# A change to a kernel

A Trainium2 kernel in Tile. Each change is traced through the code before it is run; then its result is given, and at the end why.

## The kernel

This version passes the check below.

~~~python
from contextlib import ExitStack
import concourse.bass as bass
import concourse.tile as tile
from concourse import mybir
from concourse.masks import make_identity, make_upper_triangular
from concourse._compat import with_exitstack
F32 = mybir.dt.float32
I32 = mybir.dt.int32
U32 = mybir.dt.uint32
AF = mybir.ActivationFunctionType
ALU = mybir.AluOpType
AX = mybir.AxisListType
PSUM = bass.MemoryType.PSUM
DRAM = bass.MemoryType.DRAM
P = 128
LN_EPS = 1e-5
NORM_EPS = 1e-6
@with_exitstack
def linear_attention_then_moe(
    ctx: ExitStack,
    tc: tile.TileContext,
    x: bass.AP,
    wqT: bass.AP,
    bq: bass.AP,
    wkT: bass.AP,
    bk: bass.AP,
    wvT: bass.AP,
    bv: bass.AP,
    woT: bass.AP,
    wgT: bass.AP,
    wgu: bass.AP,
    w2r: bass.AP,
    out: bass.AP,
):
    nc = tc.nc
    NT, HID = x.shape
    B = 2
    S = NT // B
    H = wqT.shape[1] // P
    KVW = wkT.shape[1]
    KVH = KVW // P
    GR = H // KVH
    C = HID // P
    E = wgT.shape[1]
    K = 8
    F2 = wgu.shape[1] // C
    F = F2 // 2
    FC = w2r.shape[1] // HID
    FR = F - P
    NR = 3
    NTILE = NT // P
    TB = 512
    NS = TB // P
    NBLK = S // TB
    CAP = NT
    BS = P
    LB = CAP // BS
    SNAP = 6
    N1 = 48
    assert N1 <= (SNAP * TB * K - E * (BS - 1)) // BS and N1 % 2 == 0
    NB = (NT * K + E * (BS - 1)) // BS
    NP1 = N1 // 2
    NP2 = (NB - N1 + 1) // 2
    GP2 = 60
    assert NP2 % GP2 == 0 and 2 * GP2 <= P
    dram = ctx.enter_context(tc.tile_pool(name="dram", bufs=1, space=DRAM))
    x1_d = dram.tile([NT, HID], F32, name="x1_d")
    xn_d = dram.tile([NT + P, HID], F32, name="xn_d")
    acc_d = [dram.tile([NT + P, HID], F32, name=f"acc_d{s}") for s in range(2)]
    nr_d = dram.tile([B * NBLK, KVH, GR * TB], F32, name="nr_d")
    list_d = dram.tile([E * CAP + BS, 2], F32, name="list_d")
    const = ctx.enter_context(tc.tile_pool(name="const", bufs=1))
    ident = const.tile([P, P], F32, name="ident")
    make_identity(nc, ident)
    tri = const.tile([P, P], F32, name="tri")
    make_upper_triangular(nc, tri, 1.0, diag=False)
    ones = const.tile([P, P], F32, name="ones")
    nc.vector.memset(ones, 1.0)
    eps_t = const.tile([P, 1], F32, name="eps_t")
    nc.vector.memset(eps_t, LN_EPS)
    def iota(name, shape, pattern, cm):
        with tc.tile_pool(name="tmp_" + name, bufs=1) as tmp:
            ti = tmp.tile(shape, I32, name=name + "_i")
            nc.gpsimd.iota(ti, pattern, base=0, channel_multiplier=cm)
            tf = const.tile(shape, F32, name=name)
            nc.vector.tensor_copy(tf, ti)
        return tf
    tok = iota("tok", [P, NTILE], [[P, NTILE]], 1)
    eidx = iota("eidx", [P, E], [[1, E]], 0)
    ebase = iota("ebase", [P, E], [[CAP, E]], 0)
    pidx = iota("pidx", [P, 1], [[0, 1]], 1)
    gcol = iota("gcol", [P, NP2 // GP2], [[GP2, NP2 // GP2]], 0)
    thr = iota("thr", [P, LB], [[BS, LB]], 0)
    route = ctx.enter_context(tc.tile_pool(name="route", bufs=1))
    rio = ctx.enter_context(tc.tile_pool(name="rio", bufs=2))
    rn = ctx.enter_context(tc.tile_pool(name="rn", bufs=3))
    x1p = ctx.enter_context(tc.tile_pool(name="x1p", bufs=NS + 1))
    sm = ctx.enter_context(tc.tile_pool(name="sm", bufs=3))
    cy = ctx.enter_context(tc.tile_pool(name="cy", bufs=2))
    ps_r = ctx.enter_context(tc.tile_pool(name="ps_r", bufs=1, space=PSUM))
    wg_sb = route.tile([P, C, E], F32, name="wg_sb")
    cnt1 = route.tile([P, E], F32, name="cnt1")
    def transpose_rows(psum, dst, src):
        pt = psum.tile([P, C, P], F32, tag="pt", name="pt")
        for c in range(C):
            nc.tensor.transpose(pt[:, c, :], src[:, c * P : (c + 1) * P], ident)
        nc.vector.tensor_copy(dst, pt)
    def ln_stats(pool, src):
        st = pool.tile([P, 6], F32, tag="st", name="st")
        nc.vector.bn_stats(st, src)
        mv = pool.tile([P, 2], F32, tag="mv", name="mv")
        nc.vector.bn_aggr(mv, st)
        rs = pool.tile([P, 1], F32, tag="rs", name="rs")
        nc.scalar.activation(rs, mv[:, 1:2], AF.Sqrt, bias=eps_t)
        nc.vector.reciprocal(rs, rs)
        return mv, rs
    carry = [None]
    def route_tile(i, xn):
        xnT = rn.tile([P, C, P], F32, tag="rn", name="xnT")
        transpose_rows(ps_r, xnT, xn)
        pl = ps_r.tile([P, E], F32, tag="pt", name="pl")
        for c in range(C):
            nc.tensor.matmul(pl, xnT[:, c, :], wg_sb[:, c, :], start=(c == 0), stop=(c == C - 1))
        nmx = sm.tile([P, 1], F32, tag="nmx", name="nmx")
        nc.vector.tensor_reduce(nmx, pl, AX.X, ALU.max, negate=True)
        sc = sm.tile([P, E], F32, tag="sc", name="sc")
        ssum = sm.tile([P, 1], F32, tag="ssum", name="ssum")
        nc.scalar.activation(sc, pl, AF.Exp, bias=nmx, accum_out=ssum)
        nc.vector.reciprocal(ssum, ssum)
        nc.vector.tensor_scalar_mul(sc, sc, ssum)
        top = sm.tile([P, K], F32, tag="top", name="top")
        nc.vector.max(top, sc)
        ti = sm.tile([P, K], U32, tag="ti", name="ti")
        nc.vector.max_index(ti, top, sc)
        e8 = sm.tile([P, K], F32, tag="e8", name="e8")
        nc.vector.tensor_copy(e8, ti)
        mk = sm.tile([P, E], F32, tag="mk", name="mk")
        nc.vector.match_replace(mk, top, sc, -1.0)
        nc.vector.tensor_single_scalar(mk, mk, 0.0, ALU.is_lt)
        pr = ps_r.tile([P, 2, E], F32, tag="pt", name="pr")
        nc.tensor.matmul(pr[:, 0, :], tri, mk, start=True, stop=True)
        nc.tensor.matmul(pr[:, 1, :], ones, mk, start=True, stop=True)
        tsum = sm.tile([P, 1], F32, tag="tsum", name="tsum")
        nc.vector.tensor_reduce(tsum, top, AX.X, ALU.add)
        nc.vector.reciprocal(tsum, tsum)
        tw = sm.tile([P, K, 2], F32, tag="tw", name="tw")
        nc.vector.tensor_copy(tw[:, :, 0], tok[:, i : i + 1].to_broadcast([P, K]))
        nc.vector.tensor_scalar_mul(tw[:, :, 1], top, tsum)
        before = ebase if carry[0] is None else carry[0]
        pos = sm.tile([P, E], F32, tag="pos", name="pos")
        nc.vector.tensor_add(pos, before, pr[:, 0, :])
        after = cy.tile([P, E], F32, tag="carry", name="after")
        nc.vector.tensor_add(after, before, pr[:, 1, :])
        carry[0] = after
        oh = sm.tile([P, K, E], F32, tag="oh", name="oh", bufs=2)
        nc.vector.tensor_tensor(
            oh,
            eidx.unsqueeze(1).to_broadcast([P, K, E]),
            e8.unsqueeze(2).to_broadcast([P, K, E]),
            ALU.is_equal,
        )
        nc.vector.tensor_mul(oh, oh, pos.unsqueeze(1).to_broadcast([P, K, E]))
        pos8 = sm.tile([P, K], F32, tag="pos8", name="pos8")
        nc.vector.tensor_reduce(pos8, oh, AX.X, ALU.add)
        pi = sm.tile([P, K], I32, tag="pi", name="pi")
        nc.vector.tensor_copy(pi, pos8)
        for k in range(K):
            nc.gpsimd.indirect_dma_start(
                out=list_d[:, :],
                out_offset=bass.IndirectOffsetOnAxis(ap=pi[:, k : k + 1], axis=0),
                in_=tw[:, k, :],
                in_offset=None,
            )
    def finish_tile(i, x1):
        rows = slice(i * P, (i + 1) * P)
        xr = rio.tile([P, HID], F32, tag="xr", name="xr")
        nc.sync.dma_start(xr, x[rows, :])
        nc.vector.tensor_add(x1, x1, xr)
        nc.sync.dma_start(x1_d[rows, :], x1)
        mv, rs = ln_stats(sm, x1)
        xn = rn.tile([P, HID], F32, tag="rn", name="xn")
        nc.vector.tensor_scalar(xn, x1, mv[:, 0:1], rs, ALU.subtract, ALU.mult)
        nc.sync.dma_start(xn_d[rows, :], xn)
        route_tile(i, xn)
    waiting = []
    def finish_next():
        if waiting:
            finish_tile(*waiting.pop(0))
    def blocks_of(pool, name, counts, shift):
        ge = rn.tile([P, E, LB // 2], F32, tag="rn", name="ge")
        nb = pool.tile([P, E, 2], F32, name=name + "_2")
        src = pool.tile([P, E], F32, name=name + "_c")
        nc.vector.tensor_scalar_add(src, counts, -float(shift))
        for o in range(2):
            ls = slice(o * LB // 2, (o + 1) * LB // 2)
            nc.vector.tensor_tensor(
                ge,
                src.unsqueeze(2).to_broadcast([P, E, LB // 2]),
                thr[:, ls].unsqueeze(1).to_broadcast([P, E, LB // 2]),
                ALU.is_gt,
            )
            nc.vector.tensor_reduce(nb[:, :, o], ge, AX.X, ALU.add)
        n = pool.tile([P, E], F32, name=name)
        nc.vector.tensor_add(n, nb[:, :, 0], nb[:, :, 1])
        return n
    def running_sum(pool, name, v):
        o = pool.tile([P, E], F32, name=name)
        nc.vector.tensor_tensor_scan(o, ones[:, :E], v, 0.0, ALU.mult, ALU.add)
        return o
    def plan_round(pool, nblk, offs, npair, gp, fixed, later=()):
        ng = npair // gp
        n2 = 2 * gp
        t = lambda name, w=ng: pool.tile([P, w], F32, name=name)
        incl = running_sum(pool, "incl", nblk)
        total = incl[:, E - 1 : E]
        half = t("half", 1)
        if fixed:
            assert fixed % 2 == 0
            nc.vector.memset(half, fixed / 2.0)
        else:
            evens = t("evens", npair)
            ev_i = rn.tile([P, npair], I32, tag="rn", name="ev_i")
            nc.gpsimd.iota(ev_i, [[2, npair]], base=0, channel_multiplier=0)
            nc.vector.tensor_copy(evens, ev_i)
            nc.vector.tensor_tensor(evens, evens, total.to_broadcast([P, npair]), ALU.is_lt)
            nc.vector.tensor_reduce(half, evens, AX.X, ALU.add)
        sec = t("sec", 1)
        nc.vector.tensor_single_scalar(sec, pidx, float(gp), ALU.is_ge)
        pin = t("pin", 1)
        nc.vector.scalar_tensor_tensor(pin, sec, -float(gp), pidx, ALU.mult, ALU.add)
        pair = t("pair")
        nc.vector.tensor_scalar(pair, gcol[:, :ng], pin, None, ALU.add)
        first = t("first", 1)
        nc.vector.tensor_mul(first, sec, half)
        blk = t("blk")
        nc.vector.tensor_scalar(blk, pair, first, None, ALU.add)
        def expert_of(name, b):
            le = pool.tile([P, ng, E], F32, name="le_" + name)
            nc.vector.tensor_tensor(
                le,
                incl.unsqueeze(1).to_broadcast([P, ng, E]),
                b.unsqueeze(2).to_broadcast([P, ng, E]),
                ALU.is_le,
            )
            ex = t("ex_" + name)
            nc.vector.tensor_reduce(ex, le, AX.X, ALU.add)
            nc.vector.tensor_scalar_min(ex, ex, float(E - 1))
            return le, ex
        le, ej = expert_of("j", blk)
        nc.vector.tensor_mul(le, le, nblk.unsqueeze(1).to_broadcast([P, ng, E]))
        lj = t("lj")
        nc.vector.tensor_reduce(lj, le, AX.X, ALU.add)
        nc.vector.tensor_sub(lj, blk, lj)
        if offs is not None:
            nc.vector.tensor_tensor(
                le,
                eidx.unsqueeze(1).to_broadcast([P, ng, E]),
                ej.unsqueeze(2).to_broadcast([P, ng, E]),
                ALU.is_equal,
            )
            nc.vector.tensor_mul(le, le, offs.unsqueeze(1).to_broadcast([P, ng, E]))
            oj = t("oj")
            nc.vector.tensor_reduce(oj, le, AX.X, ALU.add)
            nc.vector.tensor_add(lj, lj, oj)
        nc.vector.tensor_scalar_min(lj, lj, float(LB - 1))
        row = t("row")
        nc.vector.scalar_tensor_tensor(row, ej, float(LB), lj, ALU.mult, ALU.add)
        if not fixed:
            end = t("end", 1)
            nc.vector.tensor_sub(end, total, half)
            nc.vector.tensor_mul(end, end, sec)
            nc.vector.tensor_add(end, end, half)
            valid = t("valid")
            nc.vector.tensor_scalar(valid, blk, end, None, ALU.is_lt)
            nc.vector.tensor_scalar_add(row, row, -float(E * LB))
            nc.vector.tensor_mul(row, row, valid)
            nc.vector.tensor_scalar_add(row, row, float(E * LB))
        row_i = pool.tile([P, ng], I32, name="row_i")
        nc.vector.tensor_copy(row_i, row)
        blk2 = t("blk2")
        nc.vector.tensor_scalar_add(blk2, blk, -float(NR))
        _, e2 = expert_of("2", blk2)
        keep = t("keep")
        nc.vector.tensor_tensor(keep, ej, e2, ALU.is_equal)
        old = t("old")
        nc.vector.tensor_single_scalar(old, pair, float(NR), ALU.is_ge)
        nc.vector.tensor_mul(keep, keep, old)
        ew = t("ew")
        nc.vector.scalar_tensor_tensor(ew, keep, float(E), ej, ALU.mult, ALU.add)
        tid = pool.tile([P, ng, n2], I32, name="tid")
        wt = pool.tile([P, ng, n2], F32, name="wt")
        load = pool.tile([1, ng, n2], I32, name="load")
        lists = list_d.rearrange("(r f) o -> r (f o)", f=BS)
        order = ExitStack()
        for ins in later:
            order.enter_context(tc.issue_after(ins.ins))
        for g in range(ng):
            bl = rn.tile([P, BS, 2], F32, tag="rn", name="bl")
            nc.gpsimd.indirect_dma_start(
                out=bl[:n2].rearrange("p f o -> p (f o)"),
                out_offset=None,
                in_=lists,
                in_offset=bass.IndirectOffsetOnAxis(ap=row_i[:n2, g : g + 1], axis=0),
            )
            bt = rn.tile([P, 3, BS], F32, tag="rn", name="bt")
            nc.vector.tensor_copy(bt[:n2, :2, :], bl[:n2].rearrange("p f o -> p o f"))
            nc.vector.tensor_copy(bt[:n2, 2, :], ew[:n2, g : g + 1].to_broadcast([n2, P]))
            pt = ps_r.tile([P, 3, P], F32, tag="pt", name="pid")
            for o in range(3):
                nc.tensor.transpose(pt[:, o, :n2], bt[:n2, o, :], ident[:n2, :n2])
            nc.vector.tensor_copy(tid[:, g, :], pt[:, 0, :n2])
            nc.vector.tensor_copy(wt[:, g, :], pt[:, 1, :n2])
            nc.vector.tensor_copy(load[:, g, :], pt[:1, 2, :n2])
        order.close()
        return tid, wt, load
    with ExitStack() as actx:
        wts = actx.enter_context(tc.tile_pool(name="wts", bufs=1))
        xlp = actx.enter_context(tc.tile_pool(name="xlp", bufs=NBLK))
        mp = actx.enter_context(tc.tile_pool(name="mp", bufs=H))
        kva = actx.enter_context(tc.tile_pool(name="kva", bufs=1))
        sqp = actx.enter_context(tc.tile_pool(name="sqp", bufs=2 * GR + 2))
        nbp = actx.enter_context(tc.tile_pool(name="nbp", bufs=4))
        io = actx.enter_context(tc.tile_pool(name="io", bufs=5))
        lnp = actx.enter_context(tc.tile_pool(name="lnp", bufs=C))
        wk2 = actx.enter_context(tc.tile_pool(name="wk2", bufs=2))
        ps_acc = actx.enter_context(tc.tile_pool(name="ps_acc", bufs=NS, space=PSUM))
        ps_mm = actx.enter_context(tc.tile_pool(name="ps_mm", bufs=2, space=PSUM))
        ps_t = actx.enter_context(tc.tile_pool(name="ps_t", bufs=1, space=PSUM))
        wk_sb = wts.tile([P, C, KVW], F32, name="wk_sb")
        wv_sb = wts.tile([P, C, KVW], F32, name="wv_sb")
        wq_sb = wts.tile([P, C, H * P], F32, name="wq_sb")
        bk_sb = wts.tile([P, KVW], F32, name="bk_sb")
        bv_sb = wts.tile([P, KVH], F32, name="bv_sb")
        bq1_sb = wts.tile([P, H], F32, name="bq1_sb")
        nbq_sb = wts.tile([P, H], F32, name="nbq_sb")
        def load_key_weights():
            for c in range(C):
                nc.scalar.dma_start(wk_sb[:, c, :], wkT[c * P : (c + 1) * P, :])
            nc.scalar.dma_start(bk_sb, bk.to_broadcast([P, KVW]))
        def clear_lists():
            empty = lnp.tile([P, BS, 2], F32, tag="ln", name="empty")
            nc.vector.memset(empty, 0.0)
            slot = lnp.tile([P, BS], I32, tag="ln", name="slot")
            nc.gpsimd.iota(slot, [[1, BS]], base=NT, channel_multiplier=0)
            nc.vector.tensor_copy(empty[:, :, 0], slot)
            nz = E * CAP // (P * BS)
            nc.sync.dma_start(
                list_d[: E * CAP, :].rearrange("(p n f) o -> p n (f o)", p=P, n=nz),
                empty.rearrange("p f o -> p (f o)").unsqueeze(1).to_broadcast([P, nz, 2 * BS]),
            )
            nc.sync.dma_start(
                list_d[E * CAP :, :].rearrange("(p f) o -> p (f o)", p=1),
                empty[:1].rearrange("p f o -> p (f o)"),
            )
        def clear_accumulators(t):
            zero = x1p.tile([P, HID], F32, tag="x1", name="zero")
            nc.vector.memset(zero, 0.0)
            if t == 0:
                nc.sync.dma_start(xn_d[NT:, :], zero)
            n0, n1 = (NTILE + 1) * t // NBLK, (NTILE + 1) * (t + 1) // NBLK
            for d in acc_d:
                nc.sync.dma_start(
                    d[n0 * P : n1 * P, :].rearrange("(n p) f -> p n f", p=P),
                    zero.unsqueeze(1).to_broadcast([P, n1 - n0, HID]),
                )
        def load_other_weights(t):
            if t == 0:
                nc.scalar.dma_start(wv_sb, wvT.rearrange("(c p) n -> p c n", p=P))
                with nc.allow_non_contiguous_dma(reason="bias of the values, a column a head"):
                    nc.scalar.dma_start(bv_sb, bv.rearrange("o (g e) -> e (o g)", e=P))
            nc.scalar.dma_start(wq_sb[:, t, :], wqT[t * P : (t + 1) * P, :])
            if t == NBLK - 1:
                nc.scalar.dma_start(bq1_sb, bq)
                nc.vector.tensor_scalar_mul(nbq_sb, bq1_sb, -1.0)
                nc.vector.tensor_scalar_add(bq1_sb, bq1_sb, 1.0)
                nc.scalar.dma_start(wg_sb, wgT.rearrange("(c p) n -> p c n", p=P))
        assert C == NBLK
        def kv_block(b, t, gt, sks):
            r0 = b * S + t * TB
            xlT = xlp.tile([P, C, TB], F32, tag="xlT", name="xlT")
            for s in range(NS):
                xb = io.tile([P, HID], F32, tag="io", name="xb")
                ld = nc.sync.dma_start(xb, x[r0 + s * P : r0 + (s + 1) * P, :])
                mv, rs = ln_stats(sm, xb)
                xl = lnp.tile([P, HID], F32, tag="ln", name="xl")
                nc.vector.tensor_scalar(xl, xb, mv[:, 0:1], rs, ALU.subtract, ALU.mult)
                transpose_rows(ps_t, xlT[:, :, s * P : (s + 1) * P], xl)
                pk = ps_mm.tile([P, KVW], F32, tag="mm", name="pk")
                for c in range(C):
                    nc.tensor.matmul(pk, xlT[:, c, s * P : (s + 1) * P], wk_sb[:, c, :],
                                     start=(c == 0), stop=(c == C - 1))
                kt = wk2.tile([P, KVW], F32, tag="tmp", name="kt")
                nc.vector.tensor_add(kt, pk, bk_sb)
                ke = wk2.tile([P, KVW], F32, tag="qe", name="ke")
                nc.scalar.activation(ke, kt, AF.Relu, scale=-1.0)
                ex = nc.scalar.activation(ke, ke, AF.Exp, scale=-1.0)
                sk = wk2.tile([P, KVW], F32, tag="sk", name="sk")
                nc.vector.scalar_tensor_tensor(sk, kt, 0.0, ke, ALU.max, ALU.add)
                begin, end = t == 0 and s == 0, t == NBLK - 1 and s == NS - 1
                for c in range(C):
                    nc.tensor.matmul(gt[c], xl[:, c * P : (c + 1) * P], sk, start=begin, stop=end)
                if begin:
                    nc.gpsimd.tensor_copy(sks, sk)
                else:
                    nc.gpsimd.tensor_add(sks, sks, sk)
            return xlT, ld.ins, ex.ins
        def finish_kv(gt, sks):
            acc = kva.tile([P, KVH, 2, P], F32, tag="acc", name="kvacc")
            gs_sb = []
            for c in range(C):
                gc = lnp.tile([P, KVW], F32, tag="ln", name="gc")
                if c % 2:
                    nc.vector.tensor_copy(gc, gt[c])
                else:
                    nc.scalar.copy(gc, gt[c])
                gs_sb.append(gc)
            pr = ps_mm.tile([P, KVW], F32, tag="mm", name="pr")
            nc.tensor.matmul(pr, ones, sks, start=True, stop=True)
            ksr = wk2.tile([P, KVW], F32, tag="tmp", name="ksr")
            nc.scalar.copy(ksr, pr)
            pc = ps_mm.tile([P, KVH, P], F32, tag="mm", name="pc")
            for g in range(KVH):
                nc.tensor.matmul(pc[:, g, :], sks[:, g * P : (g + 1) * P], ones, start=True, stop=True)
            nc.vector.tensor_copy(acc[:, :, 1, :], pc)
            for g in range(KVH):
                gs = slice(g * P, (g + 1) * P)
                pg = ps_mm.tile([P, P], F32, tag="mm", name="pg")
                for c in range(C):
                    nc.tensor.matmul(pg, wv_sb[:, c, gs], gs_sb[c][:, gs],
                                     start=(c == 0), stop=(c == C - 1))
                nc.vector.scalar_tensor_tensor(acc[:, g, 0, :], ksr[:, gs], bv_sb[:, g : g + 1], pg,
                                               ALU.mult, ALU.add)
            return acc
        def fold_wo(acc):
            ms = []
            for h in range(H):
                wo = io.tile([P, HID], F32, tag="io", name="wo")
                nc.sync.dma_start(wo, woT[h * P : (h + 1) * P, :])
                pm = ps_mm.tile([P, HID], F32, tag="mm", name="pm")
                nc.tensor.matmul(pm, acc[:, h // GR, 0, :], wo, start=True, stop=True)
                m = mp.tile([P, HID], F32, tag="m", name="m")
                nc.scalar.copy(m, pm)
                ms.append(m)
            return ms
        def attn_block(b, t, xlT, ksum, ms):
            pa = [ps_acc.tile([P, HID], F32, tag="acc", name=f"acc{s}") for s in range(NS)]
            sq, sqn = {}, {}
            def stage_q(h):
                pq = ps_mm.tile([P, TB], F32, tag="mm", name="pq")
                for c in range(C):
                    nc.tensor.matmul(pq, wq_sb[:, c, h * P : (h + 1) * P], xlT[:, c, :],
                                     start=(c == 0), stop=(c == C - 1))
                qe = wk2.tile([P, TB], F32, tag="qe", name="qe")
                nc.scalar.activation(qe, pq, AF.Relu, bias=nbq_sb[:, h : h + 1], scale=-1.0)
                nc.scalar.activation(qe, qe, AF.Exp, scale=-1.0)
                sq[h] = sqp.tile([P, TB], F32, tag="sq", name="sq")
                nc.vector.scalar_tensor_tensor(sq[h], pq, bq1_sb[:, h : h + 1], qe, ALU.add, ALU.max)
            def stage_n(g):
                pn = ps_mm.tile([P, TB], F32, tag="mm", name="pn")
                w = P // GR
                for j in range(GR):
                    nc.tensor.matmul(pn[j * w : (j + 1) * w, :], ksum[:, g, 1, :w], sq[g * GR + j],
                                     start=True, stop=True)
                nr = wk2.tile([P, TB], F32, tag="tmp", name="nr")
                nc.vector.tensor_scalar_add(nr, pn, NORM_EPS)
                nc.vector.reciprocal(nr, nr)
                rows = nr_d[b * NBLK + t, g : g + 1, :]
                nc.sync.dma_start(rows.rearrange("o (j f) -> (o j) f", j=GR), nr[::w, :])
                for j in range(GR):
                    nb = nbp.tile([P, TB], F32, tag="nb", name="nb")
                    nc.sync.dma_start(nb, rows[:, j * TB : (j + 1) * TB].to_broadcast([P, TB]))
                    h = g * GR + j
                    sqn[h] = sq.pop(h)
                    nc.vector.tensor_mul(sqn[h], sqn[h], nb)
            def stage_o(h):
                a = sqn.pop(h)
                for s in range(NS):
                    nc.tensor.matmul(pa[s], a[:, s * P : (s + 1) * P], ms[h],
                                     start=(h == 0), stop=(h == H - 1))
            for h in range(H + 2 * GR):
                if h < H:
                    stage_q(h)
                if h < H and h % GR == GR - 1:
                    stage_n(h // GR)
                if h >= 2 * GR:
                    stage_o(h - 2 * GR)
                if h % GR == GR - 1:
                    finish_next()
            for s in range(NS):
                mv, rs = ln_stats(sm, pa[s])
                x1 = x1p.tile([P, HID], F32, tag="x1", name="x1")
                nc.vector.tensor_scalar(x1, pa[s], mv[:, 0:1], rs, ALU.subtract, ALU.mult)
                waiting.append(((b * S + t * TB) // P + s, x1))
        def key_state():
            gt = [ps_acc.tile([P, KVW], F32, tag="acc", name=f"gt{c}") for c in range(C)]
            return gt, kva.tile([P, KVW], F32, tag="sks", name="sks")
        load_key_weights()
        keys = key_state()
        xls = []
        for t in range(NBLK):
            xlT, ld, ex = kv_block(0, t, *keys)
            xls.append(xlT)
            with tc.issue_after(ld), tc.issue_after(ex):
                if t == 0:
                    clear_lists()
                clear_accumulators(t)
                load_other_weights(t)
        for b in range(B):
            acc = finish_kv(*keys)
            ms = fold_wo(acc)
            for t in range(NBLK):
                attn_block(b, t, xls[t], acc, ms)
                if b * NBLK + t == SNAP:
                    nc.vector.tensor_sub(cnt1, carry[0], ebase)
                    full = blocks_of(route, "full", cnt1, BS - 1)
                    upto = running_sum(route, "upto", full)
                    f1 = route.tile([P, E], F32, name="f1")
                    nc.vector.tensor_sub(f1, full, upto)
                    nc.vector.tensor_scalar(f1, f1, float(N1), 0.0, ALU.add, ALU.max)
                    nc.vector.tensor_tensor(f1, f1, full, ALU.min)
                    round1 = plan_round(route, f1, None, NP1, NP1, N1)
            if b + 1 < B:
                keys = key_state()
                xls = []
                for t in range(NBLK):
                    xls.append(kv_block(b + 1, t, *keys)[0])
                    finish_next()
    for _ in range(NS):
        finish_next()
    assert not waiting
    with ExitStack() as mctx:
        plan = mctx.enter_context(tc.tile_pool(name="plan", bufs=1))
        x1_sb = plan.tile([P, NTILE, HID], F32, name="x1_sb")
        pairs = ExitStack()
        wp = pairs.enter_context(tc.tile_pool(name="wp", bufs=1))
        xg_p = pairs.enter_context(tc.tile_pool(name="xg_p", bufs=4))
        hp = pairs.enter_context(tc.tile_pool(name="hp", bufs=3))
        ps_a = pairs.enter_context(tc.tile_pool(name="ps_a", bufs=2, space=PSUM))
        def weights(shape, name):
            return [[wp.tile(shape, F32, name=f"{name}{s}{r}") for r in range(NR)] for s in range(2)]
        w1b = weights([P, C * F2], "w1t")
        w2b = weights([P, 2, HID], "w2t")
        w2v = w2r.rearrange("r (c h) -> (r c) h", c=FC)
        pairs.enter_context(tc.manual_schedule(engines={mybir.EngineType.SP}))
        def run_pair(r, cols, tid, wt, load, xsrc):
            hh = hp.tile([P, 2, F], F32, tag="hh", name="hh")
            for s, c0 in enumerate(cols):
                w1t, w2t = w1b[s][r], w2b[s][r]
                ld = nc.sync.value_load(load[:, c0 : c0 + 1], min_val=0, max_val=2 * E - 1)
                ex = ld & (E - 1)
                skip = {"cond": ld < E, "bounds_check": "skip_entire_dma"}
                nc.sync.dma_start(w1t, wgu[bass.ds(ex * P, P), :], **skip)
                nc.sync.dma_start(w2t[:, 0, :], w2v[bass.ds(ex * F + s * FR, P), :], **skip)
                nc.sync.dma_start(w2t[s * FR : (s + 1) * FR, 1, :],
                                  w2v[bass.ds(ex * F + (1 - s) * P, FR), :], **skip)
                xg = xg_p.tile([P, HID], F32, tag="xg", name="xg")
                nc.gpsimd.indirect_dma_start(
                    out=xg, out_offset=None, in_=xsrc,
                    in_offset=bass.IndirectOffsetOnAxis(ap=tid[:, c0 : c0 + 1], axis=0),
                )
                px = ps_a.tile([P, C, P], F32, tag="xt", name="px")
                for c in range(C):
                    nc.tensor.transpose(px[:, c, :], xg[:, c * P : (c + 1) * P], ident)
                xgT = hp.tile([P, C, P], F32, tag="xgT", name="xgT")
                nc.vector.tensor_copy(xgT, px)
                pgu = ps_a.tile([P, F2], F32, tag="gu", name="pgu")
                for c in range(C):
                    nc.tensor.matmul(pgu, xgT[:, c, :], w1t[:, c * F2 : (c + 1) * F2],
                                     start=(c == 0), stop=(c == C - 1))
                hs = hp.tile([P, F], F32, tag="hs", name="hs")
                nc.scalar.activation(hs, pgu[:, :F], AF.Silu)
                nc.vector.tensor_mul(
                    hh[:, s, :].rearrange("p (k c) -> p c k", c=FC),
                    hs.rearrange("p (c k) -> p c k", c=FC),
                    pgu[:, F:].rearrange("p (c k) -> p c k", c=FC),
                )
            hf = hh.rearrange("p s f -> p (s f)")
            ph = ps_a.tile([P, 3, P], F32, tag="ht", name="ph", bufs=1)
            for c in range(3):
                nc.tensor.transpose(ph[:, c, :], hf[:, c * P : (c + 1) * P], ident)
            hT = hp.tile([P, 3, P], F32, tag="hT", name="hT")
            nc.vector.tensor_copy(hT, ph)
            py = [ps_a.tile([P, HID], F32, tag="y", name=f"py{s}") for s in range(2)]
            for s in range(2):
                nc.tensor.matmul(py[s], hT[:, 2 * s, :], w2b[s][r][:, 0, :],
                                 start=True, stop=False)
            for s in range(2):
                rows = slice(s * FR, (s + 1) * FR)
                mm = nc.tensor.matmul(py[s], hT[rows, 1, :], w2b[s][r][rows, 1, :],
                                      start=False, stop=True)
            for s, c0 in enumerate(cols):
                ysb = hp.tile([P, HID], F32, tag="ysb", name="ysb")
                nc.scalar.activation(ysb, py[s], AF.Copy, scale=wt[:, c0 : c0 + 1])
                sc = nc.gpsimd.indirect_dma_start(
                    out=acc_d[s][:, :],
                    out_offset=bass.IndirectOffsetOnAxis(ap=tid[:, c0 : c0 + 1], axis=0),
                    in_=ysb, in_offset=None, compute_op=ALU.add,
                )
            return mm, sc
        done = []
        for i in range(NP1):
            done.append(run_pair(i % NR, (i, NP1 + i), *(a[:, 0, :] for a in round1), xn_d[: SNAP * TB, :]))
        cnt = plan.tile([P, E], F32, name="cnt")
        nc.vector.tensor_sub(cnt, carry[0], ebase)
        nblk = blocks_of(plan, "nblk", cnt, 0)
        nc.vector.tensor_sub(nblk, nblk, f1)
        round2 = plan_round(plan, nblk, f1, NP2, GP2, None, done[2 * NP1 // 3])
        for i in range(NP2):
            g, jj = divmod(i, GP2)
            if i % 3 == 0 and i // 3 < NTILE:
                t = i // 3
                nc.sync.dma_start(x1_sb[:, t, :], x1_d[t * P : (t + 1) * P, :])
            run_pair((NP1 + i) % NR, (jj, GP2 + jj), *(a[:, g, :] for a in round2), xn_d[:, :])
        pairs.close()
        fin = mctx.enter_context(tc.tile_pool(name="fin", bufs=3))
        for i in range(0, NTILE, 2):
            rows = slice(i * P, (i + 2) * P)
            aa = fin.tile([P, 2, HID], F32, tag="aa", name="aa")
            nc.sync.dma_start(aa, acc_d[0][rows, :].rearrange("(n p) f -> p n f", p=P))
            ab = fin.tile([P, 2, HID], F32, tag="ab", name="ab")
            nc.sync.dma_start(ab, acc_d[1][rows, :].rearrange("(n p) f -> p n f", p=P))
            nc.vector.tensor_add(aa, aa, ab)
            mv = fin.tile([P, 2, 2], F32, tag="mv", name="mv2")
            for n in range(2):
                st = fin.tile([P, 6], F32, tag="st", name="st2")
                nc.vector.bn_stats(st, aa[:, n, :])
                nc.vector.bn_aggr(mv[:, n, :], st)
            rs = fin.tile([P, 2], F32, tag="rs", name="rs2")
            nc.scalar.activation(rs, mv[:, :, 1], AF.Sqrt, bias=eps_t)
            nc.vector.reciprocal(rs, rs)
            nm = fin.tile([P, 2], F32, tag="nm", name="nm")
            nc.vector.scalar_tensor_tensor(nm, mv[:, :, 0], -1.0, rs, ALU.mult, ALU.mult)
            for n in range(2):
                nc.scalar.activation(ab[:, n, :], aa[:, n, :], AF.Identity,
                                     bias=nm[:, n : n + 1], scale=rs[:, n : n + 1])
                nc.gpsimd.tensor_add(ab[:, n, :], ab[:, n, :], x1_sb[:, i + n, :])
            nc.scalar.dma_start(out[rows, :].rearrange("(n p) f -> p n f", p=P), ab)
def kernel(**inputs):
    import numpy as np
    import concourse.bacc as bacc
    from concourse.bass_utils import run_bass_kernel_spmd
    a = {n: np.asarray(v) for n, v in inputs.items()}
    hs = a["L0_attn_hidden_states"]
    b, s, hid = hs.shape
    w1, v1, w2 = a["L0_ffn_w1"], a["L0_ffn_v1"], a["L0_ffn_w2"]
    e, _, f = w1.shape
    d, fp = 128, 96
    c, fc = hid // d, f // fp
    w1v1 = np.concatenate([w1.reshape(e, c, d, f), v1.reshape(e, c, d, f)], axis=3)
    laid = {
        "x": hs.reshape(b * s, hid),
        "wqT": a["L0_attn_Wq"].T,
        "bq": a["L0_attn_bq"].reshape(-1, d).T,
        "wkT": a["L0_attn_Wk"].T,
        "bk": a["L0_attn_bk"].reshape(1, -1),
        "wvT": a["L0_attn_Wv"].T,
        "bv": a["L0_attn_bv"].reshape(1, -1),
        "woT": a["L0_attn_Wo"].T,
        "wgT": a["L0_ffn_wg"].T,
        "wgu": w1v1.transpose(0, 2, 1, 3).reshape(e * d, c * 2 * f),
        "w2r": w2.reshape(e, fc, fp, hid).transpose(0, 2, 1, 3).reshape(e * fp, fc * hid),
    }
    nc = bacc.Bacc("TRN2", target_bir_lowering=False, num_devices=1)
    arrays, args = {}, []
    for name, v in laid.items():
        v = np.ascontiguousarray(v)
        arrays[f"in_{name}_dram"] = v
        args.append(nc.dram_tensor(f"in_{name}_dram", v.shape, mybir.dt.from_np(v.dtype), kind="ExternalInput").ap())
    args.append(nc.dram_tensor("out_0_dram", (b * s, hid), F32, kind="ExternalOutput").ap())
    with tile.TileContext(nc) as tc:
        linear_attention_then_moe(tc, *args)
    r = run_bass_kernel_spmd(nc, [arrays], core_ids=[0])
    return r.results[0]["out_0_dram"].reshape(b, s, hid)
~~~

## The check

Each version is built for the chip and then run in the instruction-level simulator with its race detector on. The run must end, and the outputs must be finite and agree with the reference within bounds. A version can fail by a data race, a semaphore race, a deadlock, NaN or inf, wrong values, a read of memory that it has not written, or a refusal by the build. The simulator fills memory that was never written with NaN and refuses most reads of bytes that still belong to an earlier tile. Tile gives a tile its slot at its first write; tiles of one tag take their slots in the order in which the code first writes them, while other ready work may be reordered; a deadlock over slots is found when the kernel is built.

## Change 1, to the kernel above

~~~diff
--- before.py
+++ after.py
@@ -63,6 +63,8 @@
     NP2 = (NB - N1 + 1) // 2
     GP2 = 60
     assert NP2 % GP2 == 0 and 2 * GP2 <= P
+    PARTS = [(NT * K // BS - N1) // 2, 8, 2, 2, 2, 2]
+    assert sum(PARTS) == NP2
     dram = ctx.enter_context(tc.tile_pool(name="dram", bufs=1, space=DRAM))
     x1_d = dram.tile([NT, HID], F32, name="x1_d")
     xn_d = dram.tile([NT + P, HID], F32, name="xn_d")
@@ -312,7 +314,7 @@
             nc.vector.tensor_copy(wt[:, g, :], pt[:, 1, :n2])
             nc.vector.tensor_copy(load[:, g, :], pt[:1, 2, :n2])
         order.close()
-        return tid, wt, load
+        return tid, wt, load, half
     with ExitStack() as actx:
         wts = actx.enter_context(tc.tile_pool(name="wts", bufs=1))
         xlp = actx.enter_context(tc.tile_pool(name="xlp", bufs=NBLK))
@@ -542,8 +544,8 @@
         w2b = weights([P, 2, HID], "w2t")
         w2v = w2r.rearrange("r (c h) -> (r c) h", c=FC)
         pairs.enter_context(tc.manual_schedule(engines={mybir.EngineType.SP}))
-        def run_pair(r, cols, tid, wt, load, xsrc):
-            hh = hp.tile([P, 2, F], F32, tag="hh", name="hh")
+        def prepare(r, cols, tid, wt, load, xsrc):
+            xgTs = []
             for s, c0 in enumerate(cols):
                 w1t, w2t = w1b[s][r], w2b[s][r]
                 ld = nc.sync.value_load(load[:, c0 : c0 + 1], min_val=0, max_val=2 * E - 1)
@@ -561,8 +563,14 @@
                 px = ps_a.tile([P, C, P], F32, tag="xt", name="px")
                 for c in range(C):
                     nc.tensor.transpose(px[:, c, :], xg[:, c * P : (c + 1) * P], ident)
-                xgT = hp.tile([P, C, P], F32, tag="xgT", name="xgT")
+                xgT = hp.tile([P, C, P], F32, tag="xgT", name="xgT", bufs=6)
                 nc.vector.tensor_copy(xgT, px)
+                xgTs.append(xgT)
+            return xgTs
+        def run_pair(r, cols, tid, wt, load, xgTs):
+            hh = hp.tile([P, 2, F], F32, tag="hh", name="hh")
+            for s, xgT in enumerate(xgTs):
+                w1t = w1b[s][r]
                 pgu = ps_a.tile([P, F2], F32, tag="gu", name="pgu")
                 for c in range(C):
                     nc.tensor.matmul(pgu, xgT[:, c, :], w1t[:, c * F2 : (c + 1) * F2],
@@ -599,20 +607,36 @@
             return mm, sc
         done = []
         for i in range(NP1):
-            done.append(run_pair(i % NR, (i, NP1 + i), *(a[:, 0, :] for a in round1), xn_d[: SNAP * TB, :]))
+            pair = (i % NR, (i, NP1 + i), *(a[:, 0, :] for a in round1[:3]))
+            done.append(run_pair(*pair, prepare(*pair, xn_d[: SNAP * TB, :])))
         cnt = plan.tile([P, E], F32, name="cnt")
         nc.vector.tensor_sub(cnt, carry[0], ebase)
         nblk = blocks_of(plan, "nblk", cnt, 0)
         nc.vector.tensor_sub(nblk, nblk, f1)
         round2 = plan_round(plan, nblk, f1, NP2, GP2, None, done[2 * NP1 // 3])
-        for i in range(NP2):
+        np2 = plan.tile([P, 1], I32, name="np2")
+        nc.vector.tensor_copy(np2, round2[3])
+        np2 = nc.values_load(np2[:1, :], min_val=0, max_val=NP2)
+        def pair2(i):
             g, jj = divmod(i, GP2)
-            if i % 3 == 0 and i // 3 < NTILE:
-                t = i // 3
-                nc.sync.dma_start(x1_sb[:, t, :], x1_d[t * P : (t + 1) * P, :])
-            run_pair((NP1 + i) % NR, (jj, GP2 + jj), *(a[:, g, :] for a in round2), xn_d[:, :])
+            return (NP1 + i) % NR, (jj, GP2 + jj), *(a[:, g, :] for a in round2[:3])
+        def second_round(i0, n, ready, more):
+            for i in range(i0, i0 + n):
+                if i % 3 == 0 and i // 3 < NTILE:
+                    t = i // 3
+                    nc.sync.dma_start(x1_sb[:, t, :], x1_d[t * P : (t + 1) * P, :])
+                now = ready or prepare(*pair2(i), xn_d[:, :])
+                ready = prepare(*pair2(i + 1), xn_d[:, :]) if more or i + 1 < i0 + n else None
+                run_pair(*pair2(i), now)
+            return ready
+        ready = second_round(0, PARTS[0], None, True)
+        with ExitStack() as asked:
+            for k in range(1, len(PARTS)):
+                i0 = sum(PARTS[:k])
+                asked.enter_context(tc.If(np2 > i0))
+                ready = second_round(i0, PARTS[k], ready, False)
         pairs.close()
-        fin = mctx.enter_context(tc.tile_pool(name="fin", bufs=3))
+        fin = mctx.enter_context(tc.tile_pool(name="fin", bufs=7))
         for i in range(0, NTILE, 2):
             rows = slice(i * P, (i + 2) * P)
             aa = fin.tile([P, 2, HID], F32, tag="aa", name="aa")
~~~

### Trace

1. The diff, hunk by hunk.
- Hunk 1 adds `PARTS` and `assert sum(PARTS) == NP2`. No buffers.
- Hunk 2 makes `plan_round` also return `half` (pool `route` for round 1, pool `plan` for round 2).
- Hunk 3 splits `prepare` out of `run_pair`: `value_load`, three weight DMAs into `w1b[s][r]` and `w2b[s][r]`, the gather into tag `xg`.
- Hunk 4 gives tag `xgT` 6 slots instead of 3 and moves `hh` and the `pgu` matmuls into the new `run_pair`.
- Hunk 5 adds the I32 tile `np2` and a `values_load`, prefetches pair i+1 before pair i, nests five `tc.If` blocks, and raises `fin` from 3 to 7 buffers.

2. Shapes. `assert C == NBLK` with `TB = 512` and a one-bank `pm` of `[P, HID]` point to HID = 512, C = 4, S = 2048, NT = 4096, NTILE = 32. `FR = F - P` and two halves of F filling three 128-column chunks give F = 192, FR = 64, F2 = 384. E is an input shape and is not printed. With E = 64: NB = (32768 + 8128) // 128 = 319, NP2 = (319 − 48 + 1) // 2 = 136, which is no multiple of 60 and contradicts the passing assert. With E = 32: NB = (32768 + 4064) // 128 = 287, NP2 = 240 // 2 = 120, two groups of 60. So E = 32. PARTS[0] = (256 − 48) // 2 = 104, and 104 + 8 + 8 = 120. The new assert holds.

3. Part boundaries. i0 is 104, 112, 114, 116, 118. `half` counts even numbers below `total`, that is ceil(total / 2). Pair i holds blocks i and half + i, valid when i < half and half + i < total. Total blocks are at least 256, less 48 in round 1, so half ≥ 104. A part runs when `np2 > i0`, so every skipped pair has i ≥ half and carries only the empty list. Skipping those loses no token.

4. `np2`. `half` is written by `tensor_reduce(half, evens, ...)` on all partitions. The copy F32 to I32 on VectorE, SBUF to SBUF, moves a whole number of at most 120, inside `max_val=NP2`. Written before read.

5. The `x1_sb` loads. `i % 3 == 0 and i // 3 < 32` holds last at i = 93, t = 31. All 32 loads lie in part 0, outside any `If`, so the final loop reads no unwritten row.

6. Does the prefetch overwrite weights still needed? Pair i uses r = (24 + i) % 3 = i % 3. The order in code is prepare(0) r0, prepare(1) r1, run(0), prepare(2) r2, run(1), prepare(3) r0, run(2). prepare(3) follows run(0), the last reader of r0. At i = 60 (g = 1, jj = 0): prepare(61) writes r1, whose last reader run(58) is earlier in code, and run(60) reads r0 from prepare(60). With NR = 3 the slot written is never the slot about to be read. The skip rule `keep` compares with block − 3 on the same side, and the per-slot load sequence is unchanged.

7. The hand-over into the first `If`. With `more=True`, i = 103 issues prepare(104), r = 2, before run(103), r = 1. Two `xgT` tiles and `w1b[s][2]`, `w2b[s][2]` are written outside the block and read inside it at i = 104, where `now = ready`. If the block is skipped at run time, nothing else reads them. If half = 104, pair 104 is invalid on both sides, `row` is E·LB, the gather uses tokens NT.. of `xn_d`, zeroed by `clear_accumulators(0)`. At i = 111, `more` is false and i + 1 = i0 + n, so `ready` is None, and each later part prepares its own first pair inside its own block. At i = 119 no `pair2(120)` is formed. No tile written in a skippable block is read outside it; `acc_d` was zeroed earlier.

8. Slots of `xgT`. Live at most: pair i (2) and pair i+1 (2), 4 of 6. Across the boundary 2 tiles of pair 104 are held while pair 105 takes 2 more. `xt` has 2 PSUM slots, each freed by its copy; `xg` has 4, each freed by its transposes. No first write needs a slot whose release lies later in code. PSUM tags are unchanged: xt 2, gu 2, ht 1, y 2, plus `ps_r` 1, 8 banks.

9. The SyncE queue under `manual_schedule`. The DMA of prepare(i+1) needs run(i−2) complete, which needs prepare(i−2), earlier on that queue. No cycle. Each `ld` is consumed by its three DMAs within the same `prepare`, so register use grows only by `np2`, which lives across five comparisons. The `If` blocks open inside `manual_schedule`, and `done` edges stay outside them. How the builder treats that nesting is not in the printed lines.

10. SBUF during the pairs, per partition. `wp`: 6 × 6144 + 6 × 4096 = 61440. `xg` 8192. `hp`: hh 4608, xgT 12288 (was 6144), hs 2304, hT 4608, ysb 6144 = 29952. `x1_sb` 65536. `plan` besides: tid and wt 960 each, load 960, evens 480, two `le` 512, small tiles about 1400: near 5250. Outer pools: const about 2200, route about 2850, rio 4096, rn 6144, x1p 10240, sm about 4600 (oh 2048), cy 256: near 30400. Sum: 61440 + 8192 + 29952 + 65536 + 5250 + 30400 = 200770. The Trainium skill, SBUF — State Buffer, gives about 208 KiB usable. The margin is about 12 KiB, enough for padding of small tiles.

11. SBUF in the final loop. `pairs.close()` frees wp, xg_p, hp. `fin`: 7 × (4096 + 4096) = 57344 plus small tags, well under the 99584 bytes freed. It fits.

12. Ordering of `acc_d`. The accumulating scatters to `acc_d[s]` are tracked on one DRAM tile, now partly inside blocks that are scheduled as discrete units. The final reads come after the blocks in code and depend on the same tile. The `fin` tiles reuse bytes of the closed pools, released after their last accessors.

13. Weighing. Asserts hold, space fits, slots suffice, skipped pairs are empty, and the weight ring is safe. The riskiest new access is the read of pair 104's `xgT` tiles inside `tc.If(np2 > i0)`; it is closed by the unconditional write under `second_round(0, PARTS[0], None, True)` and by `bufs=6`. What remains is builder handling of nested `If` blocks under `manual_schedule` with a tile live across the boundary, which would show as a refusal or a semaphore fault. The printed lines show no such fault, so the version is expected to pass.

Verdict before the run: it passes the check (chance of passing: 66 in 100).

### Result

The version deadlocked.

~~~text
DeadlockException: Deadlock detected!
Tile xgT_19007 (needed by I-18985, BassTileConditionalBlock from kernel.py::633) is waiting for a slot of tag 'xgT' (without tag= or offset=, a tile's tag is its name) of pool 'hp' (bufs=6); only 2 of that tag's slots are held (by xgT_18286, xgT_18309), but this control-flow block can't start until as many are free as its body uses.
If the tiles on a line above must be live at the same time, raise bufs= for their tag or give some of them another tag.
  line 694, in kernel: with tile.TileContext(nc) as tc:
~~~

## Trying a fix

The message says that the block opened at line 633 waits for slots of `xgT` in pool `hp` (bufs=6): two are held, and it cannot start until as many are free as its body uses. With `more=True`, `prepare(*pair2(i + 1), ...)` at i = 103 writes two `xgT` tiles outside `tc.If(np2 > i0)`; `run_pair` of pair 104 reads them inside. They are likely `xgT_18286` and `xgT_18309`. The body writes many more `xgT` tiles and so uses more than the 4 slots left. The held two are released only after the outermost `If`, which reads them, while an `If` nested in it waits for slots: a cycle. The setter is that hand-over through the shared tag. A repair can keep these two tiles out of the tag that the body rotates; a separate tag keeps the prefetch and does not depend on how many slots the body takes.

~~~diff
--- before.py
+++ after.py
@@ -545,5 +545,5 @@
         w2v = w2r.rearrange("r (c h) -> (r c) h", c=FC)
         pairs.enter_context(tc.manual_schedule(engines={mybir.EngineType.SP}))
-        def prepare(r, cols, tid, wt, load, xsrc):
+        def prepare(r, cols, tid, wt, load, xsrc, tag="xgT", bufs=6):
             xgTs = []
             for s, c0 in enumerate(cols):
@@ -564,5 +564,5 @@
                 for c in range(C):
                     nc.tensor.transpose(px[:, c, :], xg[:, c * P : (c + 1) * P], ident)
-                xgT = hp.tile([P, C, P], F32, tag="xgT", name="xgT", bufs=6)
+                xgT = hp.tile([P, C, P], F32, tag=tag, name=tag, bufs=bufs)
                 nc.vector.tensor_copy(xgT, px)
                 xgTs.append(xgT)
@@ -627,5 +627,7 @@
                     nc.sync.dma_start(x1_sb[:, t, :], x1_d[t * P : (t + 1) * P, :])
                 now = ready or prepare(*pair2(i), xn_d[:, :])
-                ready = prepare(*pair2(i + 1), xn_d[:, :]) if more or i + 1 < i0 + n else None
+                inside = i + 1 < i0 + n
+                slots = ("xgT", 6) if inside else ("xgT_over", 2)
+                ready = prepare(*pair2(i + 1), xn_d[:, :], *slots) if more or inside else None
                 run_pair(*pair2(i), now)
             return ready
~~~

Only pair 104 uses `xgT_over`, whose two slots the body never requests, so all six `xgT` slots can fall free once pair 103 has run. Later parts receive no tiles from outside. The new tag costs 4096 bytes a partition; step 10's sum becomes 204866 of about 212,800, which should fit. The weight tiles have permanent slots. The remaining risk is another fault in the nested blocks, hidden until now by the deadlock. Chance of passing: 80 in 100.

The patched version passed the check.

The run confirms that moving pair 104's two `xgT` tiles to a tag of their own removes the deadlock, and that 4096 more bytes a partition fit; the patched version was not run on a chip. The patch cures the fault for the check. It keeps the prefetch across the boundary, the six `xgT` slots and the nested blocks, and gives up only that space. The run does not show how many slots the body takes.

## Why change 1 failed

The message states the deciding rule for this block: it cannot start until as many slots of `xgT` are free as its body uses. Pair 104's two tiles, written before the outermost `If` and read inside it, are released only after it, so their slots cannot come free before a block nested in it starts. The passing kernel had no `If` around the pairs, so no entry condition applied, and slots of `xgT` could be taken one at a time as earlier tiles were released.

On a chip. The build stops while the instructions are being ordered, so no program exists and nothing reaches a chip.

The trace in hindsight. Step 8 went wrong: "Across the boundary 2 tiles of pair 104 are held while pair 105 takes 2 more" and "No first write needs a slot whose release lies later in code." It counted peak live tiles, 4 of 6, as in straight-line code, and assumed without checking that a block takes slots one tile at a time. Step 7 had found the crossing tiles but asked only whether they were written before being read; step 12 called the blocks discrete units without applying that to slots. The code showed both halves: `more=True` leaves 2 tiles whose readers are inside the first `If`, and the body of the `If` nested in it creates far more than 6 tiles of the tag, 16 for pairs 112 to 119. Step 13's claims that slots suffice, that `bufs=6` helps to close this access and that the printed lines show no such fault are false. Steps 9 and 13 suspected the nesting under `manual_schedule`, which the patched version keeps and passes with. Step 13's tile live across the boundary is part of the cause, but only where it holds a slot of a tag that the body also needs; in a tag of its own it passes.

To carry over. When a change wraps part of a software-pipelined loop in nested `tc.If` blocks, list for each rotating tag the tiles written before the outermost block and last read inside or after it, and check that the remaining free slots cover what the whole body of each nested block that does not read them uses, not its peak live count. A nested block that creates more tiles of the tag than there are free slots, while tiles of the tag written before the outermost block have their readers not in it but in a block around it or after it, is a likely build deadlock.
